# A change to a kernel

A Trainium2 kernel in raw Bass. Each change is traced through the code before it is run; then its result is given, and at the end why.

## The inputs

From the reference program:

~~~python
kernel_name = 'mk_gps_d1_gnn_r8_370fe0'
~~~

The reference program's inputs, by name, type and shape:

~~~text
x: float32 [6250, 256]
src: int32 [106250]
dst: int32 [106250]
L0_gnn_W1: float32 [256, 512]
L0_gnn_attn_l1: float32 [8, 64]
L0_gnn_attn_r1: float32 [8, 64]
L0_gnn_W2: float32 [512, 256]
L0_gnn_attn_l2: float32 [1, 256]
L0_gnn_attn_r2: float32 [1, 256]
L0_mix_Wq: float32 [256, 256]
L0_mix_Wkv: float32 [512, 256]
L0_mix_Wproj: float32 [256, 256]
L0_mix_bproj: float32 [256]
L0_ffn_Wr: float32 [256, 8]
L0_ffn_br: float32 [8]
L0_ffn_W1: float32 [8, 256, 256]
L0_ffn_b1: float32 [8, 256]
L0_ffn_g1: float32 [8, 256]
L0_ffn_be1: float32 [8, 256]
L0_ffn_m1: float32 [8, 256]
L0_ffn_v1: float32 [8, 256]
L0_ffn_W2: float32 [8, 256, 256]
L0_ffn_b2: float32 [8, 256]
L0_ffn_g2: float32 [8, 256]
L0_ffn_be2: float32 [8, 256]
L0_ffn_m2: float32 [8, 256]
L0_ffn_v2: float32 [8, 256]
L0_ffn_Wo: float32 [8, 256, 256]
L0_ffn_bo: float32 [8, 256]
~~~

## The kernel

This version passes the check below. Parts that the changes do not touch are left out, as marked.

~~~python
import concourse.bass as bass
from concourse import mybir
from contextlib import ExitStack
F32 = mybir.dt.float32
BF16 = mybir.dt.bfloat16
F32R = mybir.dt.float32r
I32 = mybir.dt.int32
ALU = mybir.AluOpType
ACT = mybir.ActivationFunctionType
AX = mybir.AxisListType
P = 128
NODES = 6250
D = 256
NB = 49
NP = NB * P
EDGES = 106250
G = 17
T = NB * G
E = 8
HEADS = 8
MH = D // HEADS
# ... lines 22 to 27 stand in the diff
GN = GB * P // 2
assert P * T >= EDGES and NP >= NODES and NB % GB == 0
class Layer:
    def __init__(self, name, heads, width, act_heads):
        self.name, self.heads, self.width = name, heads, width
        self.dim = width // heads
        self.table = width + 8
        self.row = width + 2 * heads
# ... lines 36 to 42 stand in the diff
        eng.wait_ge(sem, value)
def sweep(eng, body, first=None):
    body(0, 0, 0)
    body(1, 1, 0)
    with eng.Fori(1, NB // 2, 1) as t:
        body(t * 2, 0, t)
        body(t * 2 + 1, 1, t)
    body(NB - 1, 0, NB // 2)
def wait_apart(eng, own, sem, value, passed):
    eng.wait_ge(sem, value)
    own.sem_inc(passed)
def groups(eng, first, main):
    last = NB // GB - 1
# ... lines 56 to 62 left out
class Steps:
    def __init__(self, eng, sem, passed=None):
        self.eng, self.sem, self.base, self.n = eng, sem, 0, 0
        self.passed = passed
    def __call__(self, ins):
        ins.then_inc(self.sem, 1)
        self.n += 1
        return ins
    def done(self):
        self.eng.wait_ge(self.sem, self.base + self.n)
    def block(self, n, per):
        self.base, self.n, self.per = n * per, 0, per
    def end(self):
        assert self.n == self.per, (self.n, self.per)
def broad(ap, n):
    return ap.unsqueeze(len(ap.shape)).to_broadcast([*ap.shape, n])
class Scope:
    def __init__(self, nc, tag):
        self.nc, self.tag, self.stack, self.held = nc, tag, ExitStack(), []
# ... lines 82 to 90 left out
    def sb(self, name, shape, dt=F32):
        return self.stack.enter_context(self.nc.sbuf_tensor(f"{self.tag}_{name}", shape, dt))
    def ps(self, name, shape, dt=F32):
        return self.stack.enter_context(self.nc.psum_tensor(f"{self.tag}_{name}", shape, dt))
    def sem(self, name):
        self.held.append(self.nc.alloc_semaphore(f"{self.tag}_{name}"))
        return self.held[-1]
    def sems(self, name, n=2):
        return [self.sem(f"{name}{i}") for i in range(n)]
    def block(self):
        return self.stack.enter_context(self.nc.Block())
# ... lines 102 to 124 stand in the diff
        sd = s.sb("sd", [P, NB])
        rstd = s.sb("rstd", [P, NB])
# ... lines 127 to 183 stand in the diff
            nc.gpsimd.iota(iop_i[:, :], [[0, 1]], base=0, channel_multiplier=1).then_inc(iota_made, 1)
            nc.gpsimd.memset(blank[:, :], 0.0).then_inc(blanked, 1)
        @block.vector
        def _(dve):
# ... lines 188 to 217 stand in the diff
                c(nc.vector.bn_aggr(mv[:, n, :], stats[:, n, :]))
            c.done()
            nc.vector.tensor_scalar(rstd[:, :], mv[:, :, 1], 1e-5, None, ALU.add).then_inc(mv_ready, 1)
# ... lines 221 to 227 stand in the diff
                                        mv[:, bass.ds(n, 1), 0:1].rearrange("p a d -> p (a d)"),
                                        rstd[:, bass.ds(n, 1)], ALU.subtract, ALU.mult).then_inc(xn_ready, 1)
            norm(0, 0)
            def vec(n, b, use):
                if not (isinstance(n, int) and n == NB - 1):
# ... lines 233 to 288 stand in the diff
                act.wait_ge(lr_copied, n + 1)
                act.dma_start(a["table1"][bass.ds(n * P, P), :], frow[:, b, :]).then_inc(row_out[b], 16)
            sweep(act, sca)
            act.dma_start(a["er1"].rearrange("(n p) h -> p n h", p=P), k.er[:, :, :]).then_inc(er_out, 16)
            act.wait_ge(er_out, 16)
            act.wait_ge(row_out[0], 16 * (NB // 2 + 1))
            act.wait_ge(row_out[1], 16 * (NB // 2))
        @block.tensor
        def _(pe):
            def transposes(n, b):
                pe.wait_ge(xn_ready, n + 1)
                wait(pe, xt_ready, n - 1)
                for m in range(2):
                    last = nc.tensor.transpose(p_t[b][:, m * P:(m + 1) * P], xn[:, b, m * P:(m + 1) * P], k.ident[:, :])
                last.then_inc(t_ready, 1)
# ... lines 304 to 331 stand in the diff
                    last = nc.tensor.matmul(p_h, oneh[:, b, g, :], onel[:, b, g, :],
                                            start=False, stop=False, skip_group_check=True)
# ... lines 334 to 352 stand in the diff
        nc.gpsimd.indirect_dma_start(
            out=a["starts"], out_offset=bass.IndirectOffsetOnAxis(ap=k.first[:, n:n + 1], axis=0),
            in_=k.er[:, n, :], in_offset=None, bounds_check=P * T - 1, oob_is_err=False).then_inc(done, 16)
    pool.wait_ge(done, 16 * NB)
def index_pass(nc, a, k):
    with Scope(nc, "at") as s:
# ... lines 359 to 371 left out
        step, nxt_in, nxt_set = s.sem("step"), s.sem("nxt_in"), s.sem("nxt_set")
        sum_asked, summed = s.sem("sum_asked"), s.sem("summed")
        turn_asked, turned = s.sem("turn_asked"), s.sem("turned")
# ... lines 375 to 386 left out
        def _(dve):
# ... lines 388 to 399 left out
            nc.vector.tensor_scalar(own_row[:, :], k.ident[:, :], own[:, 0:1], None, ALU.mult).then_inc(sum_asked, 1)
# ... lines 401 to 411 left out
            dve.wait_ge(turned, 1)
# ... lines 413 to 429 left out
            c(nc.vector.tensor_tensor(cross[:, :], cross[:, :], k.has[:, :], ALU.mult))
            c(nc.vector.tensor_scalar(strip[:, 0, :], strip[:, 0, :], -float(P), None, ALU.add))
            c.done()
            c(nc.vector.tensor_tensor(strip[:, 0, :], strip[:, 0, :], cross[:, :], ALU.mult))
            c.done()
            nc.vector.tensor_scalar(k.tail[:, :], strip[:, 0, :], float(P), None, ALU.add).then_inc(index_ready, 1)
        @block.tensor
        def _(pe):
            pe.wait_ge(sum_asked, 1)
            nc.tensor.matmul(p_s[:, 0:P], ones[:, :], own_row[:, :], start=True, stop=True)
            nc.tensor.matmul(p_s[0:NB, P:P + 1], below[:, :], cum[:, P - 1:P], start=True, stop=True).then_inc(summed, 1)
            pe.wait_ge(turn_asked, 1)
# ... lines 442 to 447 stand in the diff
        self.wproj = s.sb("wproj", [P, 2, D])
        self.bproj = s.sb("bproj", [P, D])
        self.q = s.sb("q", [P, 2, D])
        self.x = s.sb("x", [P, 2, D])
        self.xb = s.sb("xb", [P, 2, D])
        self.dmax = s.sb("dmax", [P, 2, D])
        self.att = s.sb("att", [P, 2, 2, P])
        self.res = s.sb("res", [P, 2, D])
        self.p_ad = [s.ps(f"p_ad{i}", [P, 512]) for i in range(2)]
        self.p_o = [s.ps(f"p_o{i}", [P, 512]) for i in range(2)]
        self.loaded, self.step, self.passed = s.sem("mix_loaded"), s.sem("mix_step"), s.sem("mix_passed")
        self.q_in, self.x_in, self.res_out = s.sems("q_in"), s.sems("x_in"), s.sems("res_out")
        self.ad_ready, self.att_ready, self.o_ready = s.sem("ad_ready"), s.sem("att_ready"), s.sem("o_ready")
        self.res_ready, self.x_added = s.sem("res_ready"), s.sem("x_added")
    def load_weights(self, sp):
        a = self.a
        sp.dma_start(self.wproj[:, :, :], a["wproj"].rearrange("(k p) n -> p k n", p=P)).then_inc(self.loaded, 16)
        sp.dma_start(self.bproj[:, :], a["bproj"].to_broadcast([P, D])).then_inc(self.loaded, 16)
    def load(self, sp, n, b):
        at = bass.ds(n * P, P)
        if not isinstance(n, int) or n >= 2:
            wait_apart(sp, self.nc.sync, self.ad_ready, n - 1, self.passed)
            wait_apart(sp, self.nc.sync, self.res_ready, n - 1, self.passed)
        sp.dma_start(self.q[:, b, :], self.a["qt"][at, :]).then_inc(self.q_in[b], 16)
        sp.dma_start(self.x[:, b, :], self.a["x"][at, :]).then_inc(self.x_in[b], 16)
    def store(self, sp, n, b):
        wait_apart(sp, self.nc.sync, self.res_ready, n + 1, self.passed)
        sp.dma_start(self.a["res"][bass.ds(n * P, P), :], self.res[:, b, :]).then_inc(self.res_out[b], 16)
    def stored(self, sp):
        sp.wait_ge(self.res_out[0], 16 * (NB // 2 + 1))
        sp.wait_ge(self.res_out[1], 16 * (NB // 2))
    def quotient(self, dve, n, b, use):
        nc, c = self.nc, Steps(dve, self.step)
        c.base = n * 2
# ... lines 482 to 486 left out
        nc.vector.tensor_tensor(self.att[:, b, :, :].rearrange("p m v -> p (m v)"), self.p_ad[b][:, 0:D],
                                self.dmax[:, b, :], ALU.mult).then_inc(self.att_ready, 1)
    def residual(self, dve, n, b, use):
        nc = self.nc
        if isinstance(n, int) and n == 0:
            dve.wait_ge(self.loaded, 32)
        dve.wait_ge(self.o_ready, n + 1)
        dve.wait_ge(self.x_in[b], use * 16 + 16)
        wait(dve, self.res_out[b], use * 16)
# ... lines 496 to 498 left out
    def products(self, pe, n, b, use):
        nc, k = self.nc, self.k
        if isinstance(n, int) and n == 0:
            pe.wait_ge(self.loaded, 32)
        pe.wait_ge(self.q_in[b], use * 16 + 16)
        wait(pe, self.att_ready, n - 1)
        for m in range(2):
            q = self.q[:, b, m * P:(m + 1) * P]
            nc.tensor.matmul(self.p_ad[b][:, m * P:(m + 1) * P], k.cbd[:, m, :], q, start=True, stop=True)
            last = nc.tensor.matmul(self.p_ad[b][:, D + m * P:D + (m + 1) * P], k.kbd[:, m, :], q, start=True, stop=True)
        last.then_inc(self.ad_ready, 1)
        pe.wait_ge(self.att_ready, n + 1)
        wait(pe, self.res_ready, n - 1)
        for m in range(2):
            last = nc.tensor.matmul(self.p_o[b][:, 0:D], self.att[:, b, m, :], self.wproj[:, m, :], start=m == 0, stop=m == 1)
        last.then_inc(self.o_ready, 1)
def edge_pass(nc, a, k, L):
# ... lines 516 to 519 left out
    with Scope(nc, "e" + i_) as s:
# ... lines 521 to 546 left out
        p_m = [s.ps(f"p_m{i}", [P, 512]) for i in range(2)]
        p_t = s.ps("p_t", [P, 512])
        p_d = s.ps("p_d", [P, 512])
        er_in, er0_in, step, er_ready = s.sem("er_in"), s.sem("er0_in"), s.sem("step"), s.sem("er_ready")
        idx_ready, rows_in = s.sem("idx_ready"), s.sems("rows_in")
        passed, passed_sp, d_ready, wr_ready = s.sem("passed"), s.sem("passed_sp"), s.sem("d_ready"), s.sem("wr_ready")
        scaled, summed = s.sem("scaled"), s.sem("summed")
        dm_ready, den_ready = s.sems("dm_ready"), s.sem("den_ready")
        stored = s.sems("stored")
        max_asked, max_spread = s.sem("max_asked"), s.sem("max_spread")
        exp_asked, exp_done = s.sem("exp_asked"), s.sem("exp_done")
# ... lines 558 to 563 stand in the diff
            sp.dma_start(er[:, :, :], a["starts"].rearrange("(p t) h -> p t h", p=P)).then_inc(er_in, 16)
            out = sums.rearrange("(p t) r -> p t r", p=P)
# ... lines 566 to 583 stand in the diff
            sp.wait_ge(tail_out, 32)
            sp.wait_ge(stored[0], 16 * NB)
            sp.wait_ge(stored[1], 16 * NB)
        @block.gpsimd
        def _(pool):
            nc.gpsimd.indirect_dma_start(out=er0[:, :], out_offset=None, in_=er_table,
                                         in_offset=bass.IndirectOffsetOnAxis(ap=k.dst[:, 0:1], axis=0)).then_inc(er0_in, 16)
            def gather(n, b, use):
                wait(pool, summed, (n - 1) * G)
                nc.gpsimd.sem_inc(passed)
                nc.gpsimd.tensor_copy(idx[:, b, :], k.src[:, bass.ds(n * G, G)]).then_inc(idx_ready, 1)
                pool.wait_ge(idx_ready, n + 1)
                nc.gpsimd.sem_inc(passed)
                for g in range(G):
                    nc.gpsimd.indirect_dma_start(out=rows[:, b, g, :], out_offset=None, in_=table,
                                                 in_offset=bass.IndirectOffsetOnAxis(ap=idx[:, b, g:g + 1], axis=0)
                                                 ).then_inc(rows_in[b], 16)
            sweep(pool, gather)
# ... lines 602 to 607 stand in the diff
            c(nc.vector.memset(rflat[:, :], -BIG))
# ... lines 609 to 613 left out
            c(nc.vector.memset(none[:, L.max:R], -BIG))
# ... lines 615 to 625 left out
            def batch(n, b, use):
                c.block(n, per)
                c.base = n * per + start
                dve.wait_ge(rows_in[b], use * (16 * G) + 16 * G)
# ... lines 630 to 652 left out
                wait(dve, stored[0], n * 16)
                wait(dve, summed, n * G)
# ... lines 655 to 657 left out
                c(nc.vector.tensor_tensor(ring[:, 0, 0, 0:W].rearrange(by_head, h=H),
                                          ring[:, 1, LENGTH[1] - 1, 0:W].rearrange(by_head, h=H),
                                          broad(wr[:, b, :, 0], dim), ALU.mult))
                wait(dve, den_ready, n)
                c.done()
                c(nc.vector.tensor_tensor(wr[:, b, :, 0:1], wr[:, b, :, 0:1], dext[:, 1 - b, :, G:G1], ALU.mult))
                dve.wait_ge(scaled, n * G + 1)
                nc.vector.tensor_tensor(ring[:, 0, 0, 0:W], ring[:, 0, 0, 0:W], rows[:, b, 0, 0:W], ALU.add).then_inc(summed, 1)
                c.done()
                nc.vector.tensor_tensor_scan(dext[:, b, :, :].rearrange(flat), kext[:, :, :].rearrange(flat),
                                             wr[:, b, :, :].rearrange(flat), 0.0, ALU.mult, ALU.add).then_inc(den_ready, 1)
                for i, (c0, c1) in enumerate(HALVES):
                    if i == 1:
                        wait(dve, stored[1], n * 16)
# ... lines 672 to 677 stand in the diff
                        dve.wait_ge(scaled, n * G + (j + 1))
                        dve.wait_ge(summed, n * G + j)
                        nc.vector.scalar_tensor_tensor(ring[:, i, j - c0, 0:W], prev, kext[:, 0, j + 1:j + 2],
# ... lines 681 to 686 stand in the diff
            dve.wait_ge(summed, T)
            c(nc.vector.tensor_scalar(om[:, :], k.open[:, :], -1.0, BIG, ALU.add, ALU.mult))
            c(nc.vector.tensor_scalar(pen[:, :], k.group[:, :], -1.0, BIG, ALU.add, ALU.mult))
            c.done()
            c(nc.vector.tensor_scalar(mm[:, :], final[:, L.max:R], om[:, 0:1], None, ALU.add))
            c.done()
            for h in range(H):
                last = nc.vector.tensor_scalar(diag[:, h, :], k.ident[:, :], mm[:, h:h + 1], None, ALU.mult)
# ... lines 695 to 707 left out
            nc.vector.tensor_tensor(ts[:, W:W + H], final[:, W:W + H], sc[:, 1, :], ALU.mult).then_inc(tail_asked, 1)
            dve.wait_ge(tail_summed, 1)
            nc.vector.tensor_copy(tl[:, 0:W], p_t[:, 0:W])
            nc.vector.tensor_copy(tl[:, W:W + H], p_d[:, 0:H])
            nc.vector.tensor_copy(tl[:, L.max:R], gm[:, :]).then_inc(tail_ready, 1)
        @block.scalar
        def _(act):
            def weights(n, b, use):
                act.wait_ge(d_ready, n + 1)
                wait(act, summed, (n - 1) * G)
                nc.scalar.activation(wr[:, b, :, :].rearrange("p h j -> p (h j)"),
                                     d[:, :, :].rearrange("p h j -> p (h j)"), ACT.Exp).then_inc(wr_ready, 1)
# ... lines 720 to 725 stand in the diff
                                                        scale=wr[:, b, h, j + 1:j + 2])
                        last.then_inc(scaled, 1)
                    act.wait_ge(den_ready, n + 1)
                    wait(act, stored[i], n * 16)
                    nc.scalar.copy(ring[:, i, 0:c1 - c0, W:W + H], dext[:, b, :, 1 + c0:1 + c1].rearrange("p h j -> p j h"))
                    nc.scalar.copy(ring[:, i, 0:c1 - c0, L.max:R],
                                   mext[:, b, :, 1 + c0:1 + c1].rearrange("p h j -> p j h")).then_inc(dm_ready[i], 1)
            act.wait_ge(er_ready, 1)
            sweep(act, weights)
            act.wait_ge(exp_asked, 1)
            nc.scalar.activation(sc[:, 1, :], sc[:, 0, :], ACT.Exp).then_inc(exp_done, 1)
        @block.tensor
# ... lines 738 to 743 stand in the diff
                last = nc.tensor.matmul(p_m[i][:, 0:w], ones[:, :], diag[:, 4 * i:min(4 * i + 4, H), :].rearrange("p h v -> p (h v)"),
# ... lines 745 to 747 left out
            nc.tensor.matmul(p_t[:, 0:W], k.group[:, :], ts[:, 0:W], start=True, stop=True)
            nc.tensor.matmul(p_d[:, 0:H], k.group[:, :], ts[:, W:W + H], start=True, stop=True).then_inc(tail_summed, 1)
def hidden_pass(nc, a, k):
    L = L1
    with Scope(nc, "hi") as s:
        w2 = s.sb("w2", [P, 4, D + 16])
        alr = s.sb("alr", [P, 2, D])
        prod = s.sb("prod", [P, 4, D])
# ... lines 756 to 767 left out
        frow = s.sb("frow", [P, 2, L2.table])
        p_t = [s.ps(f"p_t{i}", [P, 512]) for i in range(2)]
        p_f = [s.ps(f"p_f{i}", [P, 512]) for i in range(2)]
        loaded, step, wlr_ready = s.sem("loaded"), s.sem("step"), s.sem("wlr_ready")
        rows_in, d_ready, sc_ready = s.sems("rows_in", 2 * GB), s.sem("d_ready"), s.sem("sc_ready")
        agg_ready, neg_ready, pos_ready, ex_ready = s.sem("agg_ready"), s.sem("neg_ready"), s.sem("pos_ready"), s.sem("ex_ready")
        hid_ready, t_ready, ht_ready, f_ready = s.sem("hid_ready"), s.sem("t_ready"), s.sem("ht_ready"), s.sem("f_ready")
        er_kept, row_copied, row_out, er_out = s.sem("er_kept"), s.sem("row_copied"), s.sems("row_out"), s.sem("er_out")
# ... lines 776 to 778 left out
        def _(sp):
            sp.dma_start(w2[:, :, 0:D], a["w2"].rearrange("(k p) n -> p k n", p=P)).then_inc(loaded, 16)
            sp.dma_start(alr[:, 0, :], a["al2"].to_broadcast([P, D])).then_inc(loaded, 16)
            sp.dma_start(alr[:, 1, :], a["ar2"].to_broadcast([P, D])).then_inc(loaded, 16)
        def scatter(pool, n):
            pool.wait_ge(er_kept, n + 1)
            nc.gpsimd.indirect_dma_start(
                out=a["starts"], out_offset=bass.IndirectOffsetOnAxis(ap=k.first[:, n:n + 1], axis=0),
                in_=k.er[:, n, :], in_offset=None, bounds_check=P * T - 1, oob_is_err=False).then_inc(scattered, 16)
# ... lines 788 to 802 left out
        def _(dve):
# ... lines 804 to 806 left out
            dve.wait_ge(loaded, 48)
# ... lines 808 to 813 left out
            def shares(g, gb):
                c1.block(g, 6)
                at = rows[:, gb * GB:(gb + 1) * GB, :, :]
# ... lines 817 to 844 left out
            def main(g, gb, gu, more):
                for i in range(GB):
                    n, b = g * GB + i, (gb + i) % 2
                    at = rows[:, gb * GB + i, :, :]
# ... lines 849 to 864 left out
        def _(act):
            def exponents(g, gb):
                act.wait_ge(d_ready, g + 1)
                wait(act, agg_ready, (g - 1) * GB)
                nc.scalar.activation(sc[:, gb, :, :, :], d[:, :, :, :], ACT.Exp).then_inc(sc_ready, 1)
            def turned(n, b):
                act.wait_ge(t_ready, n + 1)
                wait(act, f_ready, n - 1)
                nc.scalar.copy(ht[:, b, :, :].rearrange("p k v -> p (k v)"), p_t[b][:, :]).then_inc(ht_ready, 1)
# ... lines 874 to 926 left out
def final_pass(nc, a, k):
    L = L2
# ... lines 929 to 932 left out
    with Scope(nc, "fi") as s:
        SLOTS, PIECE = 3, 2
# ... lines 935 to 957 left out
        xt = s.sb("xt", [P, 2, 2, GB * P], F32R)
# ... lines 959 to 966 left out
        p_h = [s.ps(f"p_h{i}", [P, 512]) for i in range(4)]
        p_y = [s.ps(f"p_y{i}", [P, 512]) for i in range(2)]
        p_t = [s.ps(f"p_t{i}", [P, 512]) for i in range(2)]
        loaded, bn_in, step, bn_ready = s.sems("loaded", SLOTS), s.sem("bn_in"), s.sem("step"), s.sem("bn_ready")
        sd_asked, sd_done, passed = s.sem("sd_asked"), s.sem("sd_done"), s.sem("passed")
# ... lines 972 to 974 left out
        xn_ready, t_ready, xt_hi, xt_ready = s.sem("xn_ready"), s.sem("t_ready"), s.sem("xt_hi"), s.sem("xt_ready")
# ... lines 976 to 985 left out
        def _(sp):
            def load(g, b, use):
                wait(sp, y_out[b], use * 16)
                if not isinstance(use, int):
                    nc.sync.sem_inc(passed)
                sp.dma_start(y[:, b, :, :], a["res"][bass.ds(g * (GB * P), GB * P), :].rearrange("(n p) d -> p n d", p=P)
                             ).then_inc(res_in, 16)
            def first():
# ... lines 994 to 999 left out
                for j in range(PIECES):
                    name, e, place, hi, lo = piece(j)
# ... lines 1002 to 1022 left out
        def _(dve):
# ... lines 1024 to 1045 left out
            def low(pieces):
                for j in pieces:
                    name, e, place, hi, lo = piece(j)
# ... lines 1049 to 1083 left out
            def spread(g):
                dve.wait_ge(x_ready, g + 1)
                nc.vector.sem_inc(passed)
                for i in range(GB):
                    c(nc.vector.bn_aggr(mv[:, i, :], stats[:, i, :]))
                c.done()
                nc.vector.tensor_scalar(var[:, :], mv[:, :, 1], 1e-5, None, ALU.add).then_inc(sd_asked, 1)
# ... lines 1091 to 1098 left out
            def turned_low(g, i):
                dve.wait_ge(xt_hi, g * GB + (i + 1))
                at = slice(i * P, (i + 1) * P)
# ... lines 1102 to 1119 left out
            def low_part(g, e, layer, r):
                mt, half = r // 2, r % 2
                at = slice(half * GN, (half + 1) * GN)
# ... lines 1123 to 1198 left out
        def _(act):
            act.wait_ge(sd_asked, 1)
            nc.scalar.activation(scale[:, :, :], shift[:, :, :], ACT.Sqrt).then_inc(sd_done, 1)
            def high(pieces):
                for j in pieces:
                    name, e, place, hi, lo = piece(j)
                    act.wait_ge(loaded[j % SLOTS], 16 * (j // SLOTS + 1))
                    nc.scalar.copy(hi, place).then_inc(wf_hi, 1)
            def exponents(g):
                act.wait_ge(d_ready, g + 1)
                wait(act, joined, g * GB)
                nc.scalar.activation(sc[:, :, :], d[:, :, :], ACT.Exp).then_inc(sc_ready, 1)
# ... lines 1211 to 1213 left out
            def turned(g):
                for i in range(GB):
                    act.wait_ge(t_ready, g * GB + (i + 1))
                    nc.scalar.copy(xt[:, HI, :, i * P:(i + 1) * P],
                                   p_t[i % 2][:, 0:D].rearrange("p (m v) -> p m v", m=2)).then_inc(xt_hi, 1)
# ... lines 1219 to 1263 left out
        def _(pe):
            def transposes(g, i):
# ... lines 1266 to 1271 left out
                last.then_inc(t_ready, 1)
# ... lines 1273 to 1278 left out
            def gate(g):
                pe.wait_ge(xt_ready, g * GB + GB)
# ... lines 1281 to 1289 left out
            def layer(g, e, lay):
                src = (xt, h[0])[lay]
                if lay == 1:
                    pe.wait_ge(h_ready, g * (E * 8) + (e * 8 + 4))
                for r in range(4):
# ... lines 1295 to 1297 left out
                    product(p_h[r][:, 0:GN], lambda part, kt: wf[lay][:, part, e, kt, mt * P:(mt + 1) * P],
                            lambda part, kt: src[:, part, kt, half * GN:(half + 1) * GN]).then_inc(h_filled, 1)
# ... lines 1300 to 1335 left out
                if more:
                    gate(g + 1)
# ... lines 1338 to 1343 stand in the diff
        k.er = k.sb("er", [P, NB, 8])
        k.hist = k.sb("hist", [NB, P])
        k.first = k.sb("first", [P, NB], I32)
        k.last = k.sb("last", [P, NB], I32)
# ... lines 1348 to 1351 left out
        k.cbd = k.sb("cbd", [P, 2, P])
        k.kbd = k.sb("kbd", [P, 2, P])
        with Scope(nc, "ed") as edges:
            k.src = edges.sb("src", [P, T], I32)
            k.dst = edges.sb("dst", [P, T], I32)
# ... lines 1357 to 1399 left out
        a[name] = nc.dram_tensor(f"scratch_{name}", shape, F32, kind="Internal").ap()
# ... lines 1401 to 1404 left out
~~~

## The check

Each version is built for the chip and then run in the instruction-level simulator with its race detector on. The run must end, and the outputs must be finite and agree with the reference within bounds. A version can fail by a data race, a semaphore race, a deadlock, NaN or inf, wrong values, a read of memory that it has not written, or a refusal by the build. The simulator fills memory that was never written with NaN and refuses most reads of bytes that still belong to an earlier tile.

## Change 1, to the kernel above

~~~diff
--- before.py
+++ after.py
@@ -22,6 +22,7 @@
 BIG = 1.0e30
 ROUND = 12582912.0
 NONE = 4.0e6
+CW = 2 * (P + 1)
 HALVES = [(0, 9), (9, 17)]
 LENGTH = [c1 - c0 for c0, c1 in HALVES]
 GB = 7
@@ -36,7 +37,7 @@
         self.den = width
         self.max = width + heads
         self.act_heads = act_heads
-L1 = Layer("l1", 8, 512, 5)
+L1 = Layer("l1", 8, 512, 4)
 L2 = Layer("l2", 1, 256, 1)
 def wait(eng, sem, value):
     if not isinstance(value, int) or value > 0:
@@ -102,23 +103,20 @@
 def node_pass(nc, a, k):
     with Scope(nc, "na") as s:
         w1 = s.sb("w1", [P, 2, 512])
-        wkv = s.sb("wkv", [P, 2, 512])
-        wq = s.sb("wq", [P, 2, D])
         alr = s.sb("alr", [P, 2, 512])
         prod = s.sb("prod", [P, 512])
         wlr = s.sb("wlr", [P, 2, 16])
         io_i = s.sb("io_i", [P, P], I32)
         iop_i = s.sb("iop_i", [P, 1], I32)
-        zero = s.sb("zero", [P, 2 * (P + 1) + P])
+        io_b = s.sb("io_b", [P, P], BF16)
+        zero = s.sb("zero", [P, P])
         hi_i = s.sb("hi_i", [P, T], I32)
         lo_i = s.sb("lo_i", [P, T], I32)
-        hi = s.sb("hi", [P, T])
-        lo = s.sb("lo", [P, T])
+        hi = s.sb("hi", [P, T], BF16)
+        lo = s.sb("lo", [P, T], BF16)
         oneh = s.sb("oneh", [P, 2, G, NB], BF16)
         onel = s.sb("onel", [P, 2, G, P], BF16)
         x = s.sb("x", [P, NB, D])
-        qt = s.sb("qt", [P, 2, D])
-        q_out, passed_sp = s.sems("q_out"), s.sem("passed_sp")
         blank = s.sb("blank", [P, T // GB * 8])
         stats = s.sb("stats", [P, NB, 6])
         mv = s.sb("mv", [P, NB, 2])
@@ -127,57 +125,48 @@
         xn = s.sb("xn", [P, 2, D])
         xt = s.sb("xt", [P, 2, 2, P])
         frow = s.sb("frow", [P, 2, L1.table])
-        kmin = s.sb("kmin", [P, 2, D])
-        kexp = s.sb("kexp", [P, 2, D])
-        kphi = s.sb("kphi", [P, 2, D])
-        vext = s.sb("vext", [P, 2, 2, P + 1])
-        qmin = s.sb("qmin", [P, 2, D])
-        qexp = s.sb("qexp", [P, 2, D])
         p_t = [s.ps(f"p_t{i}", [P, 512]) for i in range(2)]
         p_f = [s.ps(f"p_f{i}", [P, 512]) for i in range(2)]
-        p_kv = [s.ps(f"p_kv{i}", [P, 512]) for i in range(2)]
-        p_q = s.ps("p_q", [P, 512])
+        p_lr = [s.ps(f"p_lr{i}", [P, 512]) for i in range(2)]
         p_acc = s.ps("p_acc", [P, 512])
-        CW = 2 * (P + 1)
-        p_c, p_h = p_acc[:, 0:CW], p_acc[0:NB, CW:CW + P]
-        loaded, edges_in = s.sem("loaded"), s.sem("edges_in")
+        p_h = p_acc[0:NB, 0:P]
+        loaded, dst_in, src_in = s.sem("loaded"), s.sem("dst_in"), s.sem("src_in")
         iota_made, step = s.sem("iota_made"), s.sem("step")
         const_ready, wlr_ready = s.sem("const_ready"), s.sem("wlr_ready")
         x_in = s.sems("x_in", GB)
         passed, mv_ready, rstd_ready = s.sem("passed"), s.sem("mv_ready"), s.sem("rstd_ready")
         xn_ready, t_ready, xt_ready = s.sem("xn_ready"), s.sem("t_ready"), s.sem("xt_ready")
-        proj_ready, q_ready = s.sem("proj_ready"), s.sem("q_ready")
-        row_copied, row_out = s.sem("row_copied"), s.sems("row_out")
-        kmin_ready, kexp_ready, kv_ready = s.sem("kmin_ready"), s.sem("kexp_ready"), s.sem("kv_ready")
-        qmin_ready, qexp_ready, q_kept = s.sem("qmin_ready"), s.sem("qexp_ready"), s.sem("q_kept")
-        ctx_added, onehot_ready, counted = s.sem("ctx_added"), s.sem("onehot_ready"), s.sem("counted")
+        f_ready = s.sem("f_ready")
+        row_copied, row_out, xt_out = s.sem("row_copied"), s.sems("row_out"), s.sems("xt_out")
+        onehot_ready, counted = s.sem("onehot_ready"), s.sem("counted")
         lr_copied, acc_ready, er_out = s.sem("lr_copied"), s.sem("acc_ready"), s.sem("er_out")
-        blanked, blank_out = s.sem("blanked"), s.sem("blank_out")
+        blanked, blank_out, passed_sp = s.sem("blanked"), s.sem("blank_out"), s.sem("passed_sp")
         block = s.block()
         @block.sync
         def _(sp):
+            sp.dma_start(k.dst[:, :], a["dst"]).then_inc(dst_in, 16)
             for i in range(GB):
                 n = i * GB
                 sp.dma_start(x[:, n:n + GB, :], a["x"][n * P:(n + GB) * P, :].rearrange("(n p) d -> p n d", p=P)
                              ).then_inc(x_in[i], 16)
-            sp.dma_start(k.dst[:, :], a["dst"]).then_inc(edges_in, 16)
-            sp.dma_start(k.src[:, :], a["src"]).then_inc(edges_in, 16)
-            sp.dma_start(w1[:, :, :], a["w1"].rearrange("(k p) n -> p k n", p=P)).then_inc(loaded, 16)
-            sp.dma_start(wkv[:, :, :], a["wkv"].rearrange("(k p) n -> p k n", p=P)).then_inc(loaded, 16)
-            sp.dma_start(wq[:, :, :], a["wq"].rearrange("(k p) n -> p k n", p=P)).then_inc(loaded, 16)
-            sp.dma_start(alr[:, 0, :], a["al1"].to_broadcast([P, 512])).then_inc(loaded, 16)
-            sp.dma_start(alr[:, 1, :], a["ar1"].to_broadcast([P, 512])).then_inc(loaded, 16)
+                if i == 0:
+                    sp.dma_start(w1[:, :, :], a["w1"].rearrange("(k p) n -> p k n", p=P)).then_inc(loaded, 16)
+                    sp.dma_start(alr[:, 0, :], a["al1"].to_broadcast([P, 512])).then_inc(loaded, 16)
+                    sp.dma_start(alr[:, 1, :], a["ar1"].to_broadcast([P, 512])).then_inc(loaded, 16)
+            sp.dma_start(k.src[:, :], a["src"]).then_inc(src_in, 16)
             sp.wait_ge(blanked, 1)
             starts = a["starts"].rearrange("(p c t) h -> p c (t h)", p=P, c=GB)
             for i in range(GB):
                 sp.dma_start(starts[:, i, :], blank[:, :]).then_inc(blank_out, 16)
+            def keep_turned(n, b, use):
+                wait_apart(sp, nc.sync, xt_ready, n + 1, passed_sp)
+                sp.dma_start(k.turned[bass.ds(n * P, P), :], xt[:, b, :, :].rearrange("p m v -> p (m v)")
+                             ).then_inc(xt_out[b], 16)
+            sweep(sp, keep_turned)
+            sp.wait_ge(src_in, 16)
             sp.wait_ge(blank_out, 16 * GB)
-            def keep_queries(n, b, use):
-                wait_apart(sp, nc.sync, q_kept, n + 1, passed_sp)
-                sp.dma_start(a["qt"][bass.ds(n * P, P), :], qt[:, b, :]).then_inc(q_out[b], 16)
-            sweep(sp, keep_queries)
-            sp.wait_ge(q_out[0], 16 * (NB // 2 + 1))
-            sp.wait_ge(q_out[1], 16 * (NB // 2))
+            sp.wait_ge(xt_out[0], 16 * (NB // 2 + 1))
+            sp.wait_ge(xt_out[1], 16 * (NB // 2))
         @block.gpsimd
         def _(pool):
             nc.gpsimd.iota(io_i[:, :], [[1, P]], base=0, channel_multiplier=0).then_inc(iota_made, 1)
@@ -188,30 +177,31 @@
             c = Steps(dve, step, passed)
             dve.wait_ge(iota_made, 2)
             c(nc.vector.tensor_copy(k.iota[:, :], io_i[:, :]))
+            c(nc.vector.tensor_copy(io_b[:, :], io_i[:, :]))
             c(nc.vector.tensor_copy(k.iop[:, :], iop_i[:, :]))
             c(nc.vector.memset(zero[:, :], 0.0))
-            c(nc.vector.memset(vext[:, :, :, P:P + 1], 1.0))
             c.done()
             nc.vector.tensor_scalar(k.ident[:, :], k.iota[:, :], k.iop[:, 0:1], None, ALU.is_equal).then_inc(const_ready, 1)
-            dve.wait_ge(edges_in, 32)
+            dve.wait_ge(dst_in, 16)
             c(nc.vector.tensor_scalar(hi_i[:, :], k.dst[:, :], 7, None, ALU.logical_shift_right))
             c(nc.vector.tensor_scalar(lo_i[:, :], k.dst[:, :], 127, None, ALU.bitwise_and))
             c.done()
             c(nc.vector.tensor_copy(hi[:, :], hi_i[:, :]))
             c(nc.vector.tensor_copy(lo[:, :], lo_i[:, :]))
-            dve.wait_ge(loaded, 5 * 16)
-            for kt in range(2):
-                for lr in range(2):
-                    c(nc.vector.tensor_tensor(prod[:, :], w1[:, kt, :], alr[:, lr, :], ALU.mult))
-                    c.done()
-                    c(nc.vector.tensor_reduce(wlr[:, kt, 8 * lr:8 * lr + 8],
-                                              prod[:, :].rearrange("p (h d) -> p h d", h=8), AX.X, ALU.add))
-                    c.done()
-            nc.vector.memset(prod[:, 0:1], 0.0).then_inc(wlr_ready, 1)
             for n in range(NB):
                 if n % GB == 0:
                     dve.wait_ge(x_in[n // GB], 16)
                 c(nc.vector.bn_stats(stats[:, n, :], x[:, n, :]))
+                if n == GB - 1:
+                    dve.wait_ge(loaded, 3 * 16)
+                    for kt in range(2):
+                        for lr in range(2):
+                            c(nc.vector.tensor_tensor(prod[:, :], w1[:, kt, :], alr[:, lr, :], ALU.mult))
+                            c.done()
+                            c(nc.vector.tensor_reduce(wlr[:, kt, 8 * lr:8 * lr + 8],
+                                                      prod[:, :].rearrange("p (h d) -> p h d", h=8), AX.X, ALU.add))
+                            c.done()
+                    nc.vector.memset(prod[:, 0:1], 0.0).then_inc(wlr_ready, 1)
             c.done()
             nc.vector.sem_inc(passed)
             for n in range(NB):
@@ -221,7 +211,6 @@
             dve.wait_ge(rstd_ready, 1)
             c(nc.vector.reciprocal(rstd[:, :], sd[:, :]))
             c.done()
-            start = c.n
             def norm(n, b):
                 wait(dve, t_ready, n - 1)
                 nc.vector.tensor_scalar(xn[:, b, :], x[:, bass.ds(n, 1), :].rearrange("p a d -> p (a d)"),
@@ -233,56 +222,32 @@
                     norm(n + 1, 1 - b)
                 wait(dve, counted, n - 1)
                 nc.vector.tensor_tensor(oneh[:, b, :, :], broad(hi[:, bass.ds(n * G, G)], NB),
-                                        k.iota[:, 0:NB].unsqueeze(1).to_broadcast([P, G, NB]), ALU.is_equal)
+                                        io_b[:, 0:NB].unsqueeze(1).to_broadcast([P, G, NB]), ALU.is_equal)
                 nc.vector.tensor_tensor(onel[:, b, :, :], broad(lo[:, bass.ds(n * G, G)], P),
-                                        k.iota[:, :].unsqueeze(1).to_broadcast([P, G, P]),
+                                        io_b[:, :].unsqueeze(1).to_broadcast([P, G, P]),
                                         ALU.is_equal).then_inc(onehot_ready, 1)
-                dve.wait_ge(proj_ready, n + 1)
-                wait(dve, ctx_added, n - 1)
-                if isinstance(n, int) and n == NB - 1:
-                    nc.vector.tensor_scalar(vext[:, b, :, P:P + 1], k.iop[:, :].unsqueeze(1).to_broadcast([P, 2, 1]),
-                                            float(NODES - n * P), None, ALU.is_lt)
-                nc.vector.tensor_scalar(kmin[:, b, :], p_kv[b][:, 0:D], 0.0, None, ALU.min).then_inc(kmin_ready, 1)
-                dve.wait_ge(q_ready, n + 1)
-                nc.vector.tensor_scalar(qmin[:, b, :], p_q[:, 0:D], 0.0, None, ALU.min).then_inc(qmin_ready, 1)
-                nc.vector.tensor_copy(vext[:, b, :, 0:P], p_kv[b][:, D:2 * D].rearrange("p (m v) -> p m v", m=2))
+                dve.wait_ge(f_ready, n + 1)
                 wait(dve, row_out[b], use * 16)
-                nc.vector.tensor_copy(frow[:, b, 512:520], p_q[:, D:D + 8])
+                nc.vector.tensor_copy(frow[:, b, 512:520], p_lr[b][:, 0:8])
                 nc.vector.tensor_copy(k.er[:, bass.ds(n, 1), :].rearrange("p a h -> p (a h)"),
-                                      p_q[:, D + 8:D + 16]).then_inc(lr_copied, 1)
-                dve.wait_ge(kexp_ready, n + 1)
-                nc.vector.scalar_tensor_tensor(kphi[:, b, :], p_kv[b][:, 0:D], 0.0, kexp[:, b, :],
-                                               ALU.max, ALU.add).then_inc(kv_ready, 1)
-                dve.wait_ge(qexp_ready, n + 1)
-                wait(dve, q_out[b], use * 16)
-                nc.vector.scalar_tensor_tensor(
-                    qt[:, b, :], p_q[:, 0:D], 0.0, qexp[:, b, :], ALU.max, ALU.add).then_inc(q_kept, 1)
+                                      p_lr[b][:, 8:16]).then_inc(lr_copied, 1)
             sweep(dve, vec)
             dve.wait_ge(acc_ready, 1)
-            c.base, c.n = start, 0
-            c(nc.vector.memset(k.cbd[:, :, :], 0.0))
-            c(nc.vector.memset(k.kbd[:, :, :], 0.0))
-            c.done()
-            for m in range(2):
-                at = m * (P + 1)
-                for h in range(P // MH):
-                    r = slice(h * MH, (h + 1) * MH)
-                    nc.vector.tensor_copy(k.cbd[r, m, r], p_c[r, at + h * MH:at + (h + 1) * MH])
-                    c(nc.vector.tensor_copy(k.kbd[r, m, r], p_c[r, at + P:at + P + 1].to_broadcast([MH, MH])))
-            c(nc.vector.tensor_copy(k.hist[:, :], p_h))
-            c.done()
+            nc.vector.tensor_copy(k.hist[:, :], p_h)
         @block.scalar
         def _(act):
             act.wait_ge(mv_ready, 1)
             nc.scalar.activation(sd[:, :], rstd[:, :], ACT.Sqrt).then_inc(rstd_ready, 1)
+            def turned(n, b, use):
+                act.wait_ge(t_ready, n + 1)
+                wait(act, f_ready, n - 1)
+                wait(act, xt_out[b], use * 16)
+                nc.scalar.copy(xt[:, b, :, :], p_t[b][:, 0:D].rearrange("p (m v) -> p m v", m=2)).then_inc(xt_ready, 1)
+            turned(0, 0, 0)
             def sca(n, b, use):
-                act.wait_ge(t_ready, n + 1)
-                wait(act, proj_ready, n - 1)
-                nc.scalar.copy(xt[:, b, :, :], p_t[b][:, 0:D].rearrange("p (m v) -> p m v", m=2)).then_inc(xt_ready, 1)
-                act.wait_ge(kmin_ready, n + 1)
-                nc.scalar.activation(kexp[:, b, :], kmin[:, b, :], ACT.Exp).then_inc(kexp_ready, 1)
-                act.wait_ge(qmin_ready, n + 1)
-                nc.scalar.activation(qexp[:, b, :], qmin[:, b, :], ACT.Exp).then_inc(qexp_ready, 1)
+                if not (isinstance(n, int) and n == NB - 1):
+                    turned(n + 1, 1 - b, use + b)
+                act.wait_ge(f_ready, n + 1)
                 wait(act, row_out[b], use * 16)
                 nc.scalar.copy(frow[:, b, 0:512], p_f[b][:, :]).then_inc(row_copied, 1)
                 act.wait_ge(row_copied, n + 1)
@@ -304,28 +269,12 @@
             def products(n, b):
                 pe.wait_ge(xt_ready, n + 1)
                 wait(pe, row_copied, n - 1)
+                wait(pe, lr_copied, n - 1)
                 for kt in range(2):
                     nc.tensor.matmul(p_f[b][:, :], xt[:, b, kt, :], w1[:, kt, :], start=kt == 0, stop=kt == 1)
-                wait(pe, kv_ready, n - 1)
                 for kt in range(2):
-                    last = nc.tensor.matmul(p_kv[b][:, :], xt[:, b, kt, :], wkv[:, kt, :], start=kt == 0, stop=kt == 1)
-                last.then_inc(proj_ready, 1)
-                wait(pe, q_kept, n)
-                wait(pe, lr_copied, n)
-                for m in range(2):
-                    for kt in range(2):
-                        nc.tensor.matmul(p_q[:, m * P:(m + 1) * P], wq[:, kt, m * P:(m + 1) * P], xt[:, b, kt, :],
-                                         start=kt == 0, stop=kt == 1)
-                for kt in range(2):
-                    last = nc.tensor.matmul(p_q[:, D:D + 16], xt[:, b, kt, :], wlr[:, kt, :], start=kt == 0, stop=kt == 1)
-                last.then_inc(q_ready, 1)
-            def context(n, b):
-                pe.wait_ge(kv_ready, n + 1)
-                pe.wait_ge(lr_copied, n + 1)
-                for m in range(2):
-                    last = nc.tensor.matmul(p_c[:, m * (P + 1):(m + 1) * (P + 1)], kphi[:, b, m * P:(m + 1) * P],
-                                            vext[:, b, m, :], start=False, stop=False, skip_group_check=True)
-                last.then_inc(ctx_added, 1)
+                    last = nc.tensor.matmul(p_lr[b][:, 0:16], xt[:, b, kt, :], wlr[:, kt, :], start=kt == 0, stop=kt == 1)
+                last.then_inc(f_ready, 1)
             def count(n, b):
                 pe.wait_ge(onehot_ready, n + 1)
                 for g in range(G):
@@ -334,19 +283,16 @@
                 last.then_inc(counted, 1)
             pe.wait_ge(const_ready, 1)
             pe.wait_ge(wlr_ready, 1)
-            pe.wait_ge(loaded, 5 * 16)
-            nc.tensor.matmul(p_acc[:, 0:CW + P], zero[:, 0:P], zero[:, :], start=True, stop=False, skip_group_check=True)
+            pe.wait_ge(loaded, 3 * 16)
+            nc.tensor.matmul(p_acc[:, 0:P], zero[:, 0:P], zero[:, :], start=True, stop=False, skip_group_check=True)
             transposes(0, 0)
             def mat(n, b, use):
                 if not (isinstance(n, int) and n == NB - 1):
                     transposes(n + 1, 1 - b)
                 products(n, b)
                 count(n, b)
-                if not (isinstance(n, int) and n == 0):
-                    context(n - 1, 1 - b)
             sweep(pe, mat)
-            context(NB - 1, 0)
-            nc.tensor.matmul(p_acc[:, 0:CW + P], zero[:, 0:P], zero[:, :], start=False, stop=True,
+            nc.tensor.matmul(p_acc[:, 0:P], zero[:, 0:P], zero[:, :], start=False, stop=True,
                              skip_group_check=True).then_inc(acc_ready, 1)
 def scatter_starts(nc, a, k, pool, done):
     for n in range(NB):
@@ -442,6 +388,102 @@
             for i in range(3):
                 last = nc.tensor.transpose(p_r[:, i * NB:(i + 1) * NB], place[:, i, :], k.ident[0:NB, 0:NB])
             last.then_inc(turned, 1)
+class Projections:
+    def __init__(self, nc, a, k, s):
+        self.nc, self.a, self.k = nc, a, k
+        self.wkv = s.sb("wkv", [P, 2, 512])
+        self.wq = s.sb("wq", [P, 2, D])
+        self.zero = s.sb("zero", [P, CW])
+        self.xt = s.sb("xt", [P, 2, 2, P])
+        self.low = s.sb("low", [P, 2, D])
+        self.exps = s.sb("exps", [P, 2, D])
+        self.kphi = s.sb("kphi", [P, D])
+        self.vext = s.sb("vext", [P, 2, P + 1])
+        self.qt = s.sb("qt", [P, D])
+        self.p_kv, self.p_q, self.p_c = s.ps("p_kv", [P, 512]), s.ps("p_q", [P, 512]), s.ps("p_c", [P, 512])
+        self.loaded, self.zeroed, self.passed = s.sem("qkv_loaded"), s.sem("zeroed"), s.sem("qkv_passed")
+        self.xt_in, self.projected = s.sems("xt_in"), s.sem("projected")
+        self.low_ready, self.exp_ready = s.sem("low_ready"), s.sem("exp_ready")
+        self.phi_ready, self.q_kept, self.q_out = s.sem("phi_ready"), s.sem("q_kept"), s.sem("q_out")
+        self.ctx_added, self.ctx_ready, self.step = s.sem("ctx_added"), s.sem("ctx_ready"), s.sem("ctx_step")
+    def load_weights(self, sp):
+        a = self.a
+        sp.dma_start(self.wkv[:, :, :], a["wkv"].rearrange("(k p) n -> p k n", p=P)).then_inc(self.loaded, 16)
+        sp.dma_start(self.wq[:, :, :], a["wq"].rearrange("(k p) n -> p k n", p=P)).then_inc(self.loaded, 16)
+    def load(self, sp, n, b):
+        if not isinstance(n, int) or n >= 2:
+            wait_apart(sp, self.nc.sync, self.projected, n - 1, self.passed)
+        sp.dma_start(self.xt[:, b, :, :].rearrange("p m v -> p (m v)"), self.k.turned[bass.ds(n * P, P), :]
+                     ).then_inc(self.xt_in[b], 16)
+    def store(self, sp, n):
+        wait_apart(sp, self.nc.sync, self.q_kept, n + 1, self.passed)
+        sp.dma_start(self.a["qt"][bass.ds(n * P, P), :], self.qt[:, :]).then_inc(self.q_out, 16)
+    def stored(self, sp):
+        sp.wait_ge(self.q_out, 16 * NB)
+    def blank(self, dve):
+        nc = self.nc
+        nc.vector.memset(self.vext[:, :, P:P + 1], 1.0)
+        nc.vector.memset(self.zero[:, :], 0.0).then_inc(self.zeroed, 1)
+    def lows(self, dve, n):
+        nc = self.nc
+        dve.wait_ge(self.projected, n + 1)
+        wait(dve, self.ctx_added, n)
+        nc.vector.tensor_scalar(self.low[:, 0, :], self.p_kv[:, 0:D], 0.0, None, ALU.min)
+        nc.vector.tensor_scalar(self.low[:, 1, :], self.p_q[:, 0:D], 0.0, None, ALU.min).then_inc(self.low_ready, 1)
+        if isinstance(n, int) and n == NB - 1:
+            nc.vector.tensor_scalar(self.vext[:, :, P:P + 1], self.k.iop[:, :].unsqueeze(1).to_broadcast([P, 2, 1]),
+                                    float(NODES - n * P), None, ALU.is_lt)
+        nc.vector.tensor_copy(self.vext[:, :, 0:P], self.p_kv[:, D:2 * D].rearrange("p (m v) -> p m v", m=2))
+    def exponents(self, act, n):
+        act.wait_ge(self.low_ready, n + 1)
+        wait(act, self.phi_ready, n)
+        wait(act, self.q_kept, n)
+        self.nc.scalar.activation(self.exps[:, :, :], self.low[:, :, :], ACT.Exp).then_inc(self.exp_ready, 1)
+    def features(self, dve, n):
+        nc = self.nc
+        dve.wait_ge(self.exp_ready, n + 1)
+        nc.vector.scalar_tensor_tensor(self.kphi[:, :], self.p_kv[:, 0:D], 0.0, self.exps[:, 0, :],
+                                       ALU.max, ALU.add).then_inc(self.phi_ready, 1)
+        wait(dve, self.q_out, n * 16)
+        nc.vector.scalar_tensor_tensor(self.qt[:, :], self.p_q[:, 0:D], 0.0, self.exps[:, 1, :],
+                                       ALU.max, ALU.add).then_inc(self.q_kept, 1)
+    def products(self, pe, n, b, use):
+        nc = self.nc
+        if isinstance(n, int) and n == 0:
+            pe.wait_ge(self.loaded, 32)
+            pe.wait_ge(self.zeroed, 1)
+            nc.tensor.matmul(self.p_c[:, 0:CW], self.zero[:, 0:P], self.zero[:, :], start=True, stop=False,
+                             skip_group_check=True)
+        pe.wait_ge(self.xt_in[b], use * 16 + 16)
+        wait(pe, self.q_kept, n)
+        for kt in range(2):
+            nc.tensor.matmul(self.p_kv[:, :], self.xt[:, b, kt, :], self.wkv[:, kt, :], start=kt == 0, stop=kt == 1)
+        for m in range(2):
+            for kt in range(2):
+                last = nc.tensor.matmul(self.p_q[:, m * P:(m + 1) * P], self.wq[:, kt, m * P:(m + 1) * P],
+                                        self.xt[:, b, kt, :], start=kt == 0, stop=kt == 1)
+        last.then_inc(self.projected, 1)
+        pe.wait_ge(self.phi_ready, n + 1)
+        for m in range(2):
+            last = nc.tensor.matmul(self.p_c[:, m * (P + 1):(m + 1) * (P + 1)], self.kphi[:, m * P:(m + 1) * P],
+                                    self.vext[:, m, :], start=False, stop=False, skip_group_check=True)
+        last.then_inc(self.ctx_added, 1)
+    def close(self, pe):
+        self.nc.tensor.matmul(self.p_c[:, 0:CW], self.zero[:, 0:P], self.zero[:, :], start=False, stop=True,
+                              skip_group_check=True).then_inc(self.ctx_ready, 1)
+    def spread(self, dve):
+        nc, k, c = self.nc, self.k, Steps(dve, self.step)
+        dve.wait_ge(self.ctx_ready, 1)
+        c(nc.vector.memset(k.cbd[:, :, :], 0.0))
+        c(nc.vector.memset(k.kbd[:, :, :], 0.0))
+        c.done()
+        for m in range(2):
+            at = m * (P + 1)
+            for h in range(P // MH):
+                r = slice(h * MH, (h + 1) * MH)
+                nc.vector.tensor_copy(k.cbd[r, m, r], self.p_c[r, at + h * MH:at + (h + 1) * MH])
+                c(nc.vector.tensor_copy(k.kbd[r, m, r], self.p_c[r, at + P:at + P + 1].to_broadcast([MH, MH])))
+        c.done()
 class Attention:
     def __init__(self, nc, a, k, s):
         self.nc, self.a, self.k = nc, a, k
@@ -558,6 +600,7 @@
         tail_asked, tail_summed = s.sem("tail_asked"), s.sem("tail_summed")
         tail_ready, tail_out = s.sem("tail_ready"), s.sem("tail_out")
         mix = Attention(nc, a, k, s) if L is L2 else None
+        qkv = Projections(nc, a, k, s) if L is L1 else None
         block = s.block()
         @block.sync
         def _(sp):
@@ -566,18 +609,27 @@
             if mix:
                 mix.load_weights(sp)
                 mix.load(sp, 0, 0)
+            if qkv:
+                qkv.load_weights(sp)
+                qkv.load(sp, 0, 0)
             def store(n, b, use):
                 if mix and not (isinstance(n, int) and n == NB - 1):
                     mix.load(sp, n + 1, 1 - b)
+                if qkv and not (isinstance(n, int) and n == NB - 1):
+                    qkv.load(sp, n + 1, 1 - b)
                 for i, (c0, c1) in enumerate(HALVES):
                     wait_apart(sp, nc.sync, summed, n * G + c1, passed_sp)
                     wait_apart(sp, nc.sync, dm_ready[i], n + 1, passed_sp)
                     sp.dma_start(out[:, bass.ds(n * G + c0, c1 - c0), :], ring[:, i, 0:c1 - c0, :]).then_inc(stored[i], 16)
                 if mix:
                     mix.store(sp, n, b)
+                if qkv:
+                    qkv.store(sp, n)
             sweep(sp, store)
             if mix:
                 mix.stored(sp)
+            if qkv:
+                qkv.stored(sp)
             sp.wait_ge(tail_ready, 1)
             sp.dma_start(tails[0:P, :], tl[:, :]).then_inc(tail_out, 16)
             sp.dma_start(tails[P:P + 1, :], none[:, :]).then_inc(tail_out, 16)
@@ -602,6 +654,8 @@
         @block.vector
         def _(dve):
             c = Steps(dve, step)
+            if qkv:
+                qkv.blank(dve)
             c(nc.vector.memset(ring[:, :, :, :], 0.0))
             c(nc.vector.memset(mext[:, 1, :, G:G1], -BIG))
             c(nc.vector.memset(dext[:, 1, :, G:G1], 0.0))
@@ -672,6 +726,10 @@
                     for j in range(max(c0, 1), c1):
                         if mix and j == 3:
                             mix.quotient(dve, n, b, use)
+                        if qkv and j == 2:
+                            qkv.lows(dve, n)
+                        if qkv and j == 10:
+                            qkv.features(dve, n)
                         if mix and j == 12:
                             mix.residual(dve, n, b, use)
                         prev = ring[:, i, j - c0 - 1, 0:W] if j > c0 else ring[:, 1 - i, LENGTH[1 - i] - 1, 0:W]
@@ -681,6 +739,8 @@
                                                        rows[:, b, j, 0:W], ALU.mult, ALU.add).then_inc(summed, 1)
                 c.end()
             sweep(dve, batch)
+            if qkv:
+                qkv.spread(dve)
             c.base, c.n = NB * per + start, 0
             final = ring[:, 1, LENGTH[1] - 1, :]
             dve.wait_ge(dm_ready[1], NB)
@@ -720,6 +780,8 @@
                 act.wait_ge(wr_ready, n + 1)
                 for i, (c0, c1) in enumerate(HALVES):
                     for j in range(c0, c1):
+                        if qkv and j == 6:
+                            qkv.exponents(act, n)
                         for h in range(AH):
                             at = slice(h * dim, (h + 1) * dim)
                             last = nc.scalar.activation(rows[:, b, j, at], rows[:, b, j, at], ACT.Copy,
@@ -738,6 +800,9 @@
         def _(pe):
             if mix:
                 sweep(pe, lambda n, b, use: mix.products(pe, n, b, use))
+            if qkv:
+                sweep(pe, lambda n, b, use: qkv.products(pe, n, b, use))
+                qkv.close(pe)
             pe.wait_ge(max_asked, 1)
             for i in range((H + 3) // 4):
                 w = min(4, H) * P
@@ -1338,6 +1403,7 @@
             groups(pe, first, main)
 def gps_kernel(nc, a):
     with Scope(nc, "k") as k:
+        k.turned = nc.dram_tensor("scratch_turned", (NP, D), F32, kind="Internal").ap()
         k.iota = k.sb("iota", [P, P])
         k.iop = k.sb("iop", [P, 1])
         k.ident = k.sb("ident", [P, P])
~~~

### Trace

1. Hunks in order.
   - CW becomes module-level.
   - L1 `act_heads` goes from 5 to 4.
   - node_pass drops the k/v/q buffers. It adds `io_b`, makes `hi`/`lo` BF16 and `zero` [P,P], and swaps banks `p_kv`/`p_q` for `p_lr[2]`.
   - Semaphores become `dst_in`, `src_in`, `f_ready` and `xt_out[2]`. SP stores `xt` to `k.turned`.
   - DVE computes `wlr` inside the bn_stats loop. ACT `turned` runs one tile ahead. PE loses `context`.
   - Class Projections is new: 9 SBUF tensors, 3 banks, 14 semaphores.
   - edge_pass L1 calls it on SP, DVE (j 2 and 10), ACT (j 6) and PE, with `spread` after the sweep.
   - gps_kernel adds DRAM `scratch_turned`.

2. Are the node loads complete before use? `loaded` gets three DMAs (w1 and two alr), and both readers wait `3 * 16` = 48. `dst_in` gets one, and DVE waits 16 before the shift. `k.src` has no reader in the printed node code, and SP waits `src_in` 16 before its block ends. No partial count is waited on.

3. `wlr` at n == 6: each product is followed by `c.done()`, and so is each reduce. The final memset of `prod` carries `wlr_ready` after a done covering all four reduces. The bn_stats counts share the same `c`, so base 0 plus n stays consistent. `start = c.n` went together with its only printed use.

4. Is BF16 exact? `hi` is dst >> 7, 0 to 48 for node rows, `lo` is 0 to 127 and `io_b` is 0 to 127. Integers to 256 fit the 8-bit significand, so `is_equal` gives the same one-hots. `hi`, `lo` and `io_b` are finished by the `c.done()` after the stats, before the first one-hot.

5. Does `xt` get overwritten under the store DMA or the matmul? `turned(n, b, use)` waits `t_ready` n+1, `f_ready` n-1 and `xt_out[b]` use*16.
   - sca(0) calls turned(1,1,0), with no reuse.
   - sca(1) calls turned(2,0,1), which waits f_ready 1 and xt_out[0] 16, tile 0's only store.
   - sca(2t) calls use t+0 for tile 2t+1, and sca(47) calls turned(48,0,24), waiting 384 after 24 even stores.
   
   Both readers are covered. One store per `xt_out` semaphore is in flight, because the next `xt_ready` on that slot follows that wait.

6. Can running ahead deadlock the node pass? mat(n) issues transposes(n+1) before products(n). That transpose needs `xt_ready` n and `xn_ready` n+2; DVE's norm(n+1) heads vec(n) and waits `t_ready` n. ACT's turned(n+1) needs f_ready n, from mat(n-1). SP's keep_turned(n-1) needs only xt_ready n. Every wait points to an earlier stage.

7. Node PSUM: 2+2+2+1 = 7 banks. products(n) waits `row_copied` n-1 and `lr_copied` n-1, so `p_f[b]` and `p_lr[b]` from tile n-2 have been read. `p_t[b]` is guarded by `xt_ready` n-1. `p_h` reads 0:P of `p_acc`, and the start matmul covers exactly 0:P; M=49 touches quadrants the 128-row zero matmul already set. The removed context accumulation shared that bank, so nothing is lost.

8. Edge L1 PSUM is `p_m` 2, `p_t`, `p_d` and three new: 7. New SBUF bytes are 4096+2048+1032+2048+2048+2048+1024+1032+1024 = 16400. The main visible users are rows of about 70 KB, ring about 38 KB, `er` about 27 KB and src/dst 6.7 KB; some allocations are not printed, so no exact sum, but the visible total is well under the 208 KiB usable.

9. `self.xt` slots: load(n) waits `projected` n-1, i.e. products(n-2) done. store(0) issues load(1) unguarded into the unused slot 1. store(1) issues load(2) after projected 1. PE waits `xt_in[b]` use*16+16. The DRAM layout matches: row n*P+p holds (m v), 256 wide, on both sides, and node SP waits 400 and 384 on `xt_out` before ending.

10. `low`, `exps`, `kphi` and `vext` are single-buffered. Can tile n+1 overwrite tile n?
   - lows(n) writes `low`; exponents(n-1) had finished because features(n-1) waited `exp_ready` n.
   - It writes `vext` after `wait(dve, self.ctx_added, n)`, which also protects the `kphi` write in features(n).
   - exponents(n) waits phi_ready n and q_kept n before rewriting `exps`.
   - `qt` is rewritten after `q_out` n*16, all earlier stores.
   
   All four close on those lines.

11. Does PE overwrite `p_kv`/`p_q` too early? products(n) waits `q_kept` n, the last DVE read of tile n-1. The `vext` copy from `p_kv` carries no increment, but it sits on DVE ahead of the instruction that raises `phi_ready`; the Trainium skill gives VectorE a strict FIFO queue whose next op does not start until the pipe empties. It warns that a drain is not a visibility fence for a following same-engine reader, yet here the reader is PE, and between the copy and `phi_ready` lie eight chained sums and a wait on `exp_ready`. The bank is single-engine at each moment: after `phi_ready`, PE writes only `p_c`.

12. First of two writes to `low` has no increment; the second one raises `low_ready`. Could ACT read row 0 early? The two are adjacent on one FIFO engine, the second starting after the first leaves the pipe. `oneh`/`onel` use the same form with `onehot_ready`; ordering holds by in-order execution.

13. Deadlock in the edge loop: DVE batch n at j=2 waits projected n+1. PE needs xt_in (SP issued load(n) at the head of store(n-1)) and q_kept n from batch n-1. ACT reaches exponents at j=6 needing low_ready n+1, which DVE raises needing only `scaled` for j 0 and 1. DVE at j=10 needs exp_ready n+1, ahead of ACT's j=6 scaling. q_out n*16 needs qkv.store(n-1), behind ring stores of batch n-1, whose sums and `dm_ready` finish without batch n. SP's load(n+1) in store(n) waits projected n, already met. No cycle.

14. Last tile: lows(48) is called with an int, so the mask 6250 - 6144 = 106 sets the ones column after ctx_added 48. `close` follows all 49 contexts, and `spread` waits `ctx_ready`. The `p_c` zero matmul starts over 0:258 and both 129-column blocks lie inside. `k.cbd`/`k.kbd` are then read only by L2's mix; `a["qt"]` stores are waited at 784.

15. Operand legality: `scalar_tensor_tensor` has one PSUM input and one SBUF input, PSUM is never touched by DMA or GpSimd, and spread's partition slices start at 0, 32, 64, 96 on both sides.

16. `act_heads` 4: ACT's printed loop is `range(AH)` with one `scaled` per j. The lines scaling the other heads, and `per`, are left out and cannot be judged.

17. No fault was found. The riskiest new access is the single-buffered `vext`/`kphi` rewrite under PE's context matmul, closed by `wait(dve, self.ctx_added, n)`. The forecast is a pass, with residual doubt over the unseen head split.

Verdict before the run: it passes the check (chance of passing: 83 in 100).

### Result

The version passed the check. It also gave the right result on a Trainium2 chip.

## Why change 1 passed

A near version failed with a semaphore race:

~~~text
SemaphoreRace: SP (I-63) increments semaphore 101:na_edges_in from 16 to 32 and is not ordered after DVE (I-131)'s wait for it >= 16, which can be met by SP (I-52) (incremented it to 16) and also by this update: on hardware the wait may pass after either.
~~~

From that version to this one:

~~~diff
--- before.py
+++ after.py
@@ -131,5 +131,5 @@
         p_acc = s.ps("p_acc", [P, 512])
         p_h = p_acc[0:NB, 0:P]
-        loaded, edges_in = s.sem("loaded"), s.sem("edges_in")
+        loaded, dst_in, src_in = s.sem("loaded"), s.sem("dst_in"), s.sem("src_in")
         iota_made, step = s.sem("iota_made"), s.sem("step")
         const_ready, wlr_ready = s.sem("const_ready"), s.sem("wlr_ready")
@@ -145,5 +145,5 @@
         @block.sync
         def _(sp):
-            sp.dma_start(k.dst[:, :], a["dst"]).then_inc(edges_in, 16)
+            sp.dma_start(k.dst[:, :], a["dst"]).then_inc(dst_in, 16)
             for i in range(GB):
                 n = i * GB
@@ -154,5 +154,5 @@
                     sp.dma_start(alr[:, 0, :], a["al1"].to_broadcast([P, 512])).then_inc(loaded, 16)
                     sp.dma_start(alr[:, 1, :], a["ar1"].to_broadcast([P, 512])).then_inc(loaded, 16)
-            sp.dma_start(k.src[:, :], a["src"]).then_inc(edges_in, 16)
+            sp.dma_start(k.src[:, :], a["src"]).then_inc(src_in, 16)
             sp.wait_ge(blanked, 1)
             starts = a["starts"].rearrange("(p c t) h -> p c (t h)", p=P, c=GB)
@@ -164,5 +164,5 @@
                              ).then_inc(xt_out[b], 16)
             sweep(sp, keep_turned)
-            sp.wait_ge(edges_in, 32)
+            sp.wait_ge(src_in, 16)
             sp.wait_ge(blank_out, 16 * GB)
             sp.wait_ge(xt_out[0], 16 * (NB // 2 + 1))
@@ -183,5 +183,5 @@
             c.done()
             nc.vector.tensor_scalar(k.ident[:, :], k.iota[:, :], k.iop[:, 0:1], None, ALU.is_equal).then_inc(const_ready, 1)
-            dve.wait_ge(edges_in, 16)
+            dve.wait_ge(dst_in, 16)
             c(nc.vector.tensor_scalar(hi_i[:, :], k.dst[:, :], 7, None, ALU.logical_shift_right))
             c(nc.vector.tensor_scalar(lo_i[:, :], k.dst[:, :], 127, None, ALU.bitwise_and))
~~~

The place that could break most easily is the DVE's first read of `k.dst`. Before the change, DVE waited `edges_in` at 32, the sum of both loads, so no partial count was ever waited on. This change issues the dst load first and the src load after the seven x loads and the w1, al1 and ar1 loads. DVE now needs only dst.

The near version kept one `edges_in` for both loads and waited for 16. The message says that this wait can be met by I-52 and also by I-63, which takes the semaphore from 16 to 32; these are the dst and src loads, the only two on `edges_in`, with the ten x, w1, al1 and ar1 loads between them. Issue order does not help: the Trainium skill (DMA: Bandwidth & Descriptors) states that a DMA's engines post their increments separately, that completion is not FIFO per issuing engine, and that two DMAs in flight on one semaphore can fill a count early.

Here `dst_in` has one producer, so `dve.wait_ge(dst_in, 16)` means the whole dst load, and `sp.wait_ge(src_in, 16)` covers src before the block ends. The other loads and stores named here keep the rule: `loaded` is waited at its full 48, `x_in` has one semaphore per chunk, and `xt_out` and `xt_in` one per slot, with reuse guarded by waits.

The trace in hindsight. The forecast was right. Step 2 decided it: `dst_in` has one DMA, and "No partial count is waited on." It did not spell out that one semaphore shared by the dst and src loads, with DVE waiting for it at 16, would race here.

Step 13 is false where it says low_ready comes "needing only `scaled` for j 0 and 1": `lows` also waits `projected` n+1 and `ctx_added` n, and the batch waits `stored[0]` n*16 before it. Its finding of no cycle survives, since those come from PE work and stores that need ACT's j=6 of tile n-1 but not of tile n.

Steps 11 and 12 also lean on a VectorE op starting only after the one before it has left the pipe. The Trainium skill (VectorE: DVE Perf Modes) adds that a next op that is not held starts earlier, so that reason does not hold in general; the run reported no race at either place.

Steps 8 and 16 rested partly on left-out lines. The run settles both doubts: the kernel fitted, and the split with 4 ACT heads gave right values.

To carry over. When a change splits or moves DMA loads so that an engine waits for only the first of them, check that the semaphore it waits on has no other load whose increment is ordered neither after the wait nor after the increments that the wait counts, since a partial count on a semaphore so shared does not name which load finished.
